# A change to a kernel

A Trainium2 kernel in raw Bass. Each change is traced through the code before it is run; then its result is given, and at the end why.

## The inputs

The reference program's inputs, by name, type and shape:

~~~text
x: float32 [256, 512]
src: int32 [4096]
dst: int32 [4096]
edge_weight: float32 [4096]
L0_gnn_weight: float32 [512, 512]
L0_gnn_bias: float32 [512]
L1_gnn_ln_gamma: float32 [512]
L1_gnn_ln_beta: float32 [512]
L1_gnn_cheb_W: float32 [5, 512, 512]
L1_gnn_cheb_b: float32 [512]
L1_gnn_lin_W: float32 [512, 512]
L1_gnn_lin_b: float32 [512]
~~~

## The kernel

This version passes the check below.

~~~python
from contextlib import ExitStack
import numpy as np
import concourse.bass as bass
import concourse.mybir as mybir
F32 = mybir.dt.float32
F32R = mybir.dt.float32r
BF16 = mybir.dt.bfloat16
I32 = mybir.dt.int32
ALU = mybir.AluOpType
ACT = mybir.ActivationFunctionType
P = 128
N = 256
NH = N // P
E = 4096
EC = E // P
D = 512
DC = D // P
K = 5
EPS = 1e-5
GRP = 8
NG = EC // GRP
NW = 1 + K + 1
LIN = NW - 1
W_SLOT = [0, 1, 0, 2, 1, 3, 0]
RAW = 2
PIECE = 2
PC = DC // PIECE
def pieces_by(engine):
    pool = {(0, 0), (0, 1), (1, 0), (1, 1)}
    out = [(s, p) for s in range(NW) for p in range(PIECE)]
    return [x for x in out if (x in pool) == (engine == "pool")]
def low_count(s, engine):
    return sum(1 for x in pieces_by(engine) if x[0] <= s)
def build(nc, x, edges, edge_w, w0, wt, cols, rows, out):
    ctx = ExitStack()
    with ctx:
        def sb(name, shape, dt, where=ctx):
            return where.enter_context(nc.sbuf_tensor(name, shape, dt))
        def sem(name):
            return ctx.enter_context(nc.semaphore(name))
        x_sb = sb("x_sb", [P, NH, D], F32)
        x1 = sb("x1", [P, NH, D], F32)
        u = sb("u", [P, NH, D], F32)
        row_bias = sb("row_bias", [P, 3, D], F32)
        col_gb = sb("col_gb", [P, 2, DC], F32)
        t32 = sb("t32", [P, DC, N], F32)
        t_hi = sb("t_hi", [P, DC, N], F32R)
        t_lo = sb("t_lo", [P, DC, N], F32R)
        raw = sb("raw", [P, RAW, DC, D], F32)
        w_hi = [sb(f"w_hi{i}", [P, DC, D], F32R) for i in range(2)]
        w_lo = [sb(f"w_lo{i}", [P, DC, D], F32R) for i in range(2)]
        sup_hi = sb("sup_hi", [P, NH, D], F32R)
        sup_lo = sb("sup_lo", [P, NH, D], F32R)
        adj = sb("adj", [P, NH, N], F32R)
        iota_i = sb("iota_i", [P, N], I32)
        iota = sb("iota", [P, N], BF16)
        eye = sb("eye", [P, P + N], F32)
        ones = sb("ones", [P, P], F32)
        ones_r = sb("ones_r", [P, 2], F32R)
        half_neg = sb("half_neg", [P, NH], F32)
        ed_i = sb("ed_i", [P, 2, EC], I32)
        ed_f = sb("ed_f", [P, 2, EC], F32)
        ew = sb("ew", [P, EC], F32)
        ew_hi = sb("ew_hi", [P, EC], F32R)
        ew_lo = sb("ew_lo", [P, EC], F32)
        x_sum = sb("x_sum", [P, NH], F32)
        x_nmean = sb("x_nmean", [P, NH], F32)
        x_sq = sb("x_sq", [P, NH], F32)
        scratch = sb("scratch", [P, D], F32)
        stats = sb("stats", [P, 2, NH, 6], F32)
        mv = sb("mv", [P, 2, NH, 2], F32)
        ve = sb("ve", [P, 2, NH], F32)
        rs = sb("rs", [P, 2, NH], F32)
        eps1 = sb("eps1", [P, NH], F32)
        deg0 = sb("deg0", [P, NH], F32)
        dn = sb("dn", [P, NH], F32)
        sup_scale = sb("sup_scale", [P, NH], F32)
        degw = sb("degw", [P, NH], F32)
        deg_not = sb("deg_not", [P, NH], F32)
        deg_safe = sb("deg_safe", [P, NH], F32)
        dpow = sb("dpow", [P, NH], F32)
        dinv = sb("dinv", [P, NH], F32)
        dinv_m2 = sb("dinv_m2", [P, NH], F32)
        edge_mem = ExitStack()
        onehot = sb("onehot", [P, EC, 2, N], BF16, edge_mem)
        wdst = sb("wdst", [P, EC, 2, N], F32R, edge_mem)
        src_r = sb("src_r", [P, 2, GRP, N], F32R, edge_mem)
        edge_mem.close()
        w_hi += [sb(f"w_hi{i}", [P, DC, D], F32R) for i in (2, 3)]
        w_lo += [sb(f"w_lo{i}", [P, DC, D], F32R) for i in (2, 3)]
        a_lo = sb("a_lo", [P, NH, N], F32)
        aw = sb("aw", [P, NH, N], F32)
        diag = sb("diag", [P, NH, P], F32)
        p32 = sb("p32", [P, NH, N], F32)
        p_hi = sb("p_hi", [P, NH, N], F32R)
        p_lo = sb("p_lo", [P, NH, N], F32R)
        b32 = sb("b32", [P, K, NH, D], F32)
        b_hi = [sb(f"b_hi{i}", [P, NH, D], F32R) for i in range(2)]
        b_lo = [sb(f"b_lo{i}", [P, NH, D], F32R) for i in range(2)]
        act_out = sb("act_out", [P, NH, D], F32)
        leaky = sb("leaky", [P, NH, D], F32)
        res = sb("res", [P, NH, D], F32)
        bank = [ctx.enter_context(nc.psum_tensor(f"bank{i}", [P, D], F32)) for i in range(8)]
        pair_a, pair_b, pair_c, pair_d = (bank[2 * i:2 * i + 2] for i in range(4))
        count_ps, agg_ps = pair_a, pair_a
        t_ps = pair_b
        sup_ps, aw_ps = pair_c, pair_d
        deg_ps, bc_ps = pair_a[0], pair_c[0]
        z_ps = {4: pair_a, 3: pair_b, 2: pair_d, 1: pair_c, 0: pair_a}
        lin_ps = pair_b
        in_edges, in_ew, in_cols, in_rows = (sem(n) for n in ("in_edges", "in_ew", "in_cols", "in_rows"))
        in_x = [sem(f"in_x{i}") for i in range(NH)]
        in_w = [sem(f"in_w{i}") for i in range(RAW)]
        out_done = sem("out_done")
        iota_made, iota_cast, eye_clear, eye_made, ones_made, onesr_made, half_made = (sem(n) for n in (
            "iota_made", "iota_cast", "eye_clear", "eye_made", "ones_made", "onesr_made", "half_made"))
        edges_cast, ew_hi_made, ew_ready = sem("edges_cast"), sem("ew_hi_made"), sem("ew_ready")
        onehots = sem("onehots")
        wdst_hi, wdst_lo = sem("wdst_hi"), sem("wdst_lo")
        srcs = sem("srcs")
        srcs_used = sem("srcs_used")
        stats_made, mv_made, u_made, ve_made, rs_made, eps1_made = (sem(n) for n in (
            "stats_made", "mv_made", "u_made", "ve_made", "rs_made", "eps1_made"))
        xb_made = sem("xb_made")
        sum_made, mean_made, sq_made = sem("sum_made"), sem("mean_made"), sem("sq_made")
        u1_made = sem("u1_made")
        whi_made, wlo_dve, wlo_pool = sem("whi_made"), sem("wlo_dve"), sem("wlo_pool")
        turned, thi_made, tlo_made = sem("turned"), sem("thi_made"), sem("tlo_made")
        counted, adj_made, deg_done, deg_copied, dn_made, sscale_made = (sem(n) for n in (
            "counted", "adj_made", "deg_done", "deg_copied", "dn_made", "sscale_made"))
        sup_done, suphi_made, suplo_made, agg_done, x1_made, x1b_made = (sem(n) for n in (
            "sup_done", "suphi_made", "suplo_made", "agg_done", "x1_made", "x1b_made"))
        xn_made, xturned, t32_made, xhi_made, xlo_made = (sem(n) for n in (
            "xn_made", "xturned", "t32_made", "xhi_made", "xlo_made"))
        aw_done, alo_made, aw_made, guard1, guard2, dpow_made, dinv_made, dinv2_made = (sem(n) for n in (
            "aw_done", "alo_made", "aw_made", "guard1", "guard2", "dpow_made", "dinv_made", "dinv2_made"))
        diag_made, bc_done, p32_made, phi_made, plo_made = (sem(n) for n in (
            "diag_made", "bc_done", "p32_made", "phi_made", "plo_made"))
        z_done = sem("z_done")
        y_done = sem("y_done")
        b32_made, bhi_made, blo_made = sem("b32_made"), sem("bhi_made"), sem("blo_made")
        b2c_made, lin_done, xl_made, g_made, leaky_made, res_made = (sem(n) for n in (
            "b2c_made", "lin_done", "xl_made", "g_made", "leaky_made", "res_made"))
        block = ctx.enter_context(nc.Block())
        @block.sync
        def _(sp):
            sp.dma_start(ed_i[:], edges).then_inc(in_edges, 16)
            for h in range(NH):
                sp.dma_start(x_sb[:, h], x[h * P:(h + 1) * P, :]).then_inc(in_x[h], 16)
            sp.dma_start(ew[:], edge_w).then_inc(in_ew, 16)
            for s in range(NW):
                src = w0 if s == 0 else wt[s - 1]
                if s >= RAW:
                    sp.wait_ge(whi_made, PIECE * (s - RAW + 1))
                    if low_count(s - RAW, "pool"):
                        sp.wait_ge(wlo_pool, low_count(s - RAW, "pool"))
                    if low_count(s - RAW, "dve"):
                        sp.wait_ge(wlo_dve, low_count(s - RAW, "dve"))
                sp.dma_start(raw[:, s % RAW], src.rearrange("(c p) f -> p c f", p=P)).then_inc(in_w[s % RAW], 16)
                if s == 0:
                    sp.dma_start(row_bias[:], rows).then_inc(in_rows, 16)
                    sp.dma_start(col_gb[:], cols).then_inc(in_cols, 16)
            for h in range(NH):
                sp.wait_ge(res_made, h + 1)
                sp.dma_start(out[h * P:(h + 1) * P, :], res[:, h]).then_inc(out_done, 16)
            sp.wait_ge(out_done, 16 * NH)
        @block.gpsimd
        def _(pool):
            nc.gpsimd.iota(iota_i[:], pattern=[[1, N]], base=0, channel_multiplier=0).then_inc(iota_made, 1)
            nc.gpsimd.memset(eye[:], 0.0).then_inc(eye_clear, 1)
            nc.gpsimd.memset(half_neg[:], -0.5).then_inc(half_made, 1)
            pool.wait_ge(eye_clear, 1)
            nc.gpsimd.affine_select(out=eye[:], in_=eye[:], compare_op=ALU.not_equal, fill=1.0, base=P,
                                    pattern=[[-1, P + N]], channel_multiplier=1).then_inc(eye_made, 1)
            nc.gpsimd.memset(ones[:], 1.0).then_inc(ones_made, 1)
            def low(n):
                s, p = pieces_by("pool")[n]
                part = slice(p * PC, (p + 1) * PC)
                slot = W_SLOT[s]
                pool.wait_ge(whi_made, PIECE * s + p + 1)
                if s == 2:
                    pool.wait_ge(sup_done, NH)
                nc.gpsimd.tensor_tensor(w_lo[slot][:, part], raw[:, s % RAW, part],
                                        w_hi[slot][:, part].bitcast(F32), ALU.subtract).then_inc(wlo_pool, 1)
            pool.wait_ge(half_made, 1)
            pool.wait_ge(ve_made, 1)
            nc.gpsimd.tensor_tensor(rs[:, 0], ve[:, 0], half_neg[:], ALU.pow).then_inc(rs_made, 1)
            low(0)
            low(1)
            pool.wait_ge(in_rows, 16)
            pool.wait_ge(u_made, NH)
            for h in range(NH):
                nc.gpsimd.tensor_tensor(x_sb[:, h], x_sb[:, h], row_bias[:, 0], ALU.add).then_inc(xb_made, 1)
            pool.wait_ge(deg_copied, 1)
            nc.gpsimd.tensor_tensor(dn[:], deg0[:], half_neg[:], ALU.pow).then_inc(dn_made, 1)
            pool.wait_ge(rs_made, 1)
            pool.wait_ge(dn_made, 1)
            nc.gpsimd.tensor_tensor(sup_scale[:], dn[:], rs[:, 0], ALU.mult).then_inc(sscale_made, 1)
            low(2)
            low(3)
            for h in range(NH):
                pool.wait_ge(ve_made, 2 + h)
                nc.gpsimd.tensor_tensor(rs[:, 1, h:h + 1], ve[:, 1, h:h + 1], half_neg[:, 0:1],
                                        ALU.pow).then_inc(rs_made, 1)
            for h in range(NH):
                pool.wait_ge(u1_made, h + 1)
                nc.gpsimd.tensor_tensor(x1[:, h], x1[:, h], row_bias[:, 2], ALU.add).then_inc(x1b_made, 1)
            pool.wait_ge(guard2, 1)
            nc.gpsimd.tensor_tensor(dpow[:], deg_safe[:], half_neg[:], ALU.pow).then_inc(dpow_made, 1)
            for h in range(NH):
                pool.wait_ge(b32_made, 2 * NH + h + 1)
                nc.gpsimd.tensor_tensor(b32[:, 0, h], b32[:, 2, h], row_bias[:, 1],
                                        ALU.subtract).then_inc(b2c_made, 1)
        @block.scalar
        def _(act):
            def high(s):
                slot = W_SLOT[s]
                act.wait_ge(in_w[s % RAW], 16 * (s // RAW + 1))
                if s == 2:
                    act.wait_ge(sup_done, NH)
                elif slot >= 2:
                    act.wait_ge(aw_done, NH)
                elif s == 4:
                    act.wait_ge(y_done, NH)
                elif s == 6:
                    act.wait_ge(z_done, 1)
                for p in range(PIECE):
                    part = slice(p * PC, (p + 1) * PC)
                    nc.scalar.activation(w_hi[slot][:, part], raw[:, s % RAW, part], ACT.Copy).then_inc(whi_made, 1)
            def src_group(g):
                act.wait_ge(onehots, GRP * (g + 1))
                if g >= 2:
                    act.wait_ge(srcs_used, g - 1)
                nc.scalar.activation(src_r[:, g % 2], onehot[:, g * GRP:(g + 1) * GRP, 0], ACT.Copy).then_inc(srcs, 1)
            def wdst_high(g):
                for c in range(g * GRP, (g + 1) * GRP):
                    act.wait_ge(onehots, c + 1)
                    nc.scalar.activation(wdst[:, c, 0], onehot[:, c, 1], ACT.Copy,
                                         scale=ew_hi[:, c:c + 1].bitcast(F32)).then_inc(wdst_hi, 1)
            for h in range(NH):
                act.wait_ge(in_x[h], 16)
                nc.scalar.activation(scratch[:], x_sb[:, h], ACT.Copy, accum_out=x_sum[:, h:h + 1]).then_inc(sum_made, 1)
                act.wait_ge(sum_made, h + 1)
            for h in range(NH):
                act.wait_ge(mean_made, h + 1)
                nc.scalar.activation(u[:, h], x_sb[:, h], ACT.Relu, bias=x_nmean[:, h:h + 1]).then_inc(u_made, 1)
            high(0)
            for h in range(NH):
                nc.scalar.activation(scratch[:], x_sb[:, h], ACT.Square, bias=x_nmean[:, h:h + 1],
                                     accum_out=x_sq[:, h:h + 1]).then_inc(sq_made, 1)
                act.wait_ge(sq_made, h + 1)
            act.wait_ge(ew_hi_made, 1)
            for i in range(2):
                act.wait_ge(turned, NH)
                nc.scalar.activation(t_hi[:, 2 * i:2 * i + 2], t_ps[i][:].rearrange("p (c n) -> p c n", c=2),
                                     ACT.Copy).then_inc(thi_made, 1)
            wdst_high(0)
            src_group(0)
            wdst_high(1)
            for h in range(NH):
                act.wait_ge(sscale_made, 1)
                act.wait_ge(sup_done, h + 1)
                nc.scalar.activation(sup_hi[:, h], sup_ps[h][:], ACT.Copy,
                                     scale=sup_scale[:, h:h + 1]).then_inc(suphi_made, 1)
            src_group(1)
            wdst_high(2)
            high(1)
            src_group(2)
            wdst_high(3)
            src_group(3)
            act.wait_ge(in_cols, 16)
            act.wait_ge(xturned, NH)
            for c in range(DC):
                nc.scalar.activation(t32[:, c], t_ps[c // 2][:, (c % 2) * N:(c % 2 + 1) * N], ACT.Identity,
                                     scale=col_gb[:, 0, c:c + 1], bias=col_gb[:, 1, c:c + 1]).then_inc(t32_made, 1)
            def b_copy(i, k):
                for h in range(NH):
                    act.wait_ge(y_done, NH * i + h + 1)
                    nc.scalar.activation(b32[:, k, h], z_ps[k][h][:], ACT.Copy).then_inc(b32_made, 1)
            high(2)
            b_copy(0, 4)
            for h in range(NH):
                act.wait_ge(aw_done, h + 1)
                nc.scalar.activation(a_lo[:, h], aw_ps[h][:, N:2 * N], ACT.Copy).then_inc(alo_made, 1)
            high(3)
            act.wait_ge(p32_made, NH)
            nc.scalar.activation(p_hi[:], p32[:], ACT.Copy).then_inc(phi_made, 1)
            high(4)
            b_copy(1, 3)
            high(5)
            high(6)
        @block.vector
        def _(dve):
            nc.vector.memset(ones_r[:].bitcast(F32), 1.0).then_inc(onesr_made, 1)
            dve.wait_ge(iota_made, 1)
            nc.vector.tensor_copy(iota[:], iota_i[:]).then_inc(iota_cast, 1)
            dve.wait_ge(in_edges, 16)
            nc.vector.tensor_copy(ed_f[:], ed_i[:]).then_inc(edges_cast, 1)
            dve.wait_ge(in_ew, 16)
            nc.vector.tensor_copy(ew_hi[:], ew[:]).then_inc(ew_hi_made, 1)
            dve.wait_ge(ew_hi_made, 1)
            nc.vector.tensor_tensor(ew_lo[:], ew[:], ew_hi[:].bitcast(F32), ALU.subtract).then_inc(ew_ready, 1)
            dve.wait_ge(edges_cast, 1)
            dve.wait_ge(iota_cast, 1)
            def onehot_loop(first, last):
                with dve.Fori(first // GRP, last // GRP) as g:
                    for j in range(GRP):
                        for side in (0, 1):
                            made = nc.vector.tensor_scalar(onehot[:, g * GRP + j, side], iota[:],
                                                           ed_f[:, side, bass.ds(g * GRP + j, 1)], None,
                                                           ALU.is_equal)
                        made.then_inc(onehots, 1)
            def wdst_low(g):
                chunks = slice(g * GRP, (g + 1) * GRP)
                dve.wait_ge(ew_ready, 1)
                dve.wait_ge(onehots, (g + 1) * GRP)
                nc.vector.tensor_tensor(wdst[:, chunks, 1], onehot[:, chunks, 1],
                                        ew_lo[:, chunks].unsqueeze(2).broadcast_to([P, GRP, N]),
                                        ALU.mult).then_inc(wdst_lo, 1)
            def low(n):
                s, p = pieces_by("dve")[n]
                part = slice(p * PC, (p + 1) * PC)
                slot = W_SLOT[s]
                dve.wait_ge(whi_made, PIECE * s + p + 1)
                nc.vector.tensor_tensor(w_lo[slot][:, part], raw[:, s % RAW, part],
                                        w_hi[slot][:, part].bitcast(F32), ALU.subtract).then_inc(wlo_dve, 1)
            for h in range(NH):
                dve.wait_ge(sum_made, h + 1)
                nc.vector.tensor_scalar(x_nmean[:, h:h + 1], x_sum[:, h:h + 1], -1.0 / D, None,
                                        ALU.mult).then_inc(mean_made, 1)
            onehot_loop(0, 3 * GRP)
            for i in range(2):
                dve.wait_ge(thi_made, i + 1)
                nc.vector.tensor_tensor(t_lo[:, 2 * i:2 * i + 2], t_ps[i][:].rearrange("p (c n) -> p c n", c=2),
                                        t_hi[:, 2 * i:2 * i + 2].bitcast(F32), ALU.subtract).then_inc(tlo_made, 1)
            dve.wait_ge(sq_made, NH)
            nc.vector.tensor_scalar(ve[:, 0], x_sq[:], 1.0 / D, EPS, ALU.mult, ALU.add).then_inc(ve_made, 1)
            onehot_loop(3 * GRP, EC)
            dve.wait_ge(eye_made, 1)
            for q in range(NH):
                dve.wait_ge(counted, 1)
                nc.vector.scalar_tensor_tensor(out=adj[:, q], in0=count_ps[q][:, 0:N], scalar=1.0,
                                               in1=eye[:, P - q * P:P - q * P + N], op0=ALU.min,
                                               op1=ALU.add).then_inc(adj_made, 1)
            dve.wait_ge(deg_done, 1)
            nc.vector.tensor_copy(deg0[:], deg_ps[:, 0:2 * NH].rearrange("p (h t) -> p h t", t=2)[:, :, 0])\
                .then_inc(deg_copied, 1)
            wdst_low(0)
            for h in range(NH):
                dve.wait_ge(suphi_made, h + 1)
                nc.vector.scalar_tensor_tensor(out=sup_lo[:, h], in0=sup_ps[h][:], scalar=sup_scale[:, h:h + 1],
                                               in1=sup_hi[:, h].bitcast(F32), op0=ALU.mult,
                                               op1=ALU.subtract).then_inc(suplo_made, 1)
            wdst_low(1)
            for h in range(NH):
                dve.wait_ge(agg_done, h + 1)
                dve.wait_ge(dn_made, 1)
                dve.wait_ge(xb_made, h + 1)
                nc.vector.scalar_tensor_tensor(out=x1[:, h], in0=agg_ps[h][:], scalar=dn[:, h:h + 1],
                                               in1=x_sb[:, h], op0=ALU.mult, op1=ALU.add).then_inc(x1_made, 1)
                dve.wait_ge(x1_made, h + 1)
                nc.vector.bn_stats(stats[:, 0, h], x1[:, h]).then_inc(stats_made, 1)
                dve.wait_ge(stats_made, 2 * h + 1)
                nc.vector.bn_aggr(mv[:, 0, h], stats[:, 0, h]).then_inc(mv_made, 1)
                dve.wait_ge(mv_made, 2 * h + 1)
                nc.vector.tensor_scalar(u[:, h], x1[:, h], mv[:, 0, h, 0:1], 0.0,
                                        ALU.subtract, ALU.max).then_inc(u1_made, 1)
                nc.vector.tensor_scalar(eps1[:, h:h + 1], mv[:, 0, h, 1:2], EPS, EPS,
                                        ALU.add, ALU.mult).then_inc(eps1_made, 1)
                dve.wait_ge(u1_made, h + 1)
                nc.vector.bn_stats(stats[:, 1, h], u[:, h]).then_inc(stats_made, 1)
                dve.wait_ge(stats_made, 2 * h + 2)
                nc.vector.bn_aggr(mv[:, 1, h], stats[:, 1, h]).then_inc(mv_made, 1)
                dve.wait_ge(mv_made, 2 * h + 2)
                dve.wait_ge(eps1_made, h + 1)
                nc.vector.tensor_scalar(ve[:, 1, h:h + 1], mv[:, 1, h, 1:2], eps1[:, h:h + 1], None,
                                        ALU.add).then_inc(ve_made, 1)
            for h in range(NH):
                dve.wait_ge(rs_made, 2 + h)
                nc.vector.tensor_scalar(u[:, h], u[:, h], mv[:, 1, h, 0:1], rs[:, 1, h:h + 1],
                                        ALU.subtract, ALU.mult).then_inc(xn_made, 1)
            for c in range(0, DC, 2):
                dve.wait_ge(t32_made, c + 2)
                if c == 0:
                    dve.wait_ge(sup_done, NH)
                nc.vector.tensor_copy(t_hi[:, c:c + 2], t32[:, c:c + 2]).then_inc(xhi_made, 1)
                dve.wait_ge(xhi_made, c // 2 + 1)
                nc.vector.tensor_tensor(t_lo[:, c:c + 2], t32[:, c:c + 2], t_hi[:, c:c + 2].bitcast(F32),
                                        ALU.subtract).then_inc(xlo_made, 1)
            def b_split(i, k):
                hi, lo = b_hi[i % 2], b_lo[i % 2]
                if k < 3:
                    for h in range(NH):
                        dve.wait_ge(y_done, NH * i + h + 1)
                        nc.vector.tensor_tensor(b32[:, k, h], z_ps[k][h][:], b32[:, k + 2, h],
                                                ALU.subtract).then_inc(b32_made, 1)
                scale = 0.5 if k == 1 else 1.0
                for h in range(NH):
                    dve.wait_ge(b32_made, NH * i + h + 1)
                    nc.vector.tensor_scalar(hi[:, h], b32[:, k, h], scale, None, ALU.mult).then_inc(bhi_made, 1)
                for h in range(NH):
                    dve.wait_ge(bhi_made, NH * i + h + 1)
                    nc.vector.scalar_tensor_tensor(out=lo[:, h], in0=b32[:, k, h], scalar=scale,
                                                   in1=hi[:, h].bitcast(F32), op0=ALU.mult,
                                                   op1=ALU.subtract).then_inc(blo_made, 1)
            wdst_low(2)
            wdst_low(3)
            low(0)
            low(1)
            for h in range(NH):
                dve.wait_ge(alo_made, h + 1)
                nc.vector.scalar_tensor_tensor(out=aw[:, h], in0=aw_ps[h][:, 0:N], scalar=1.0, in1=a_lo[:, h],
                                               op0=ALU.mult, op1=ALU.add,
                                               accum_out=degw[:, h:h + 1]).then_inc(aw_made, 1)
            dve.wait_ge(aw_made, NH)
            nc.vector.tensor_scalar(deg_not[:], degw[:], 0.0, None, ALU.is_le).then_inc(guard1, 1)
            dve.wait_ge(guard1, 1)
            nc.vector.scalar_tensor_tensor(out=deg_safe[:], in0=degw[:], scalar=0.0, in1=deg_not[:],
                                           op0=ALU.max, op1=ALU.add).then_inc(guard2, 1)
            dve.wait_ge(dpow_made, 1)
            nc.vector.scalar_tensor_tensor(out=dinv[:], in0=degw[:], scalar=0.0, in1=dpow[:],
                                           op0=ALU.is_gt, op1=ALU.mult).then_inc(dinv_made, 1)
            dve.wait_ge(dinv_made, 1)
            nc.vector.tensor_scalar(dinv_m2[:], dinv[:], -2.0, None, ALU.mult).then_inc(dinv2_made, 1)
            for h in range(NH):
                nc.vector.tensor_scalar(diag[:, h], eye[:, P:2 * P], dinv[:, h:h + 1], None,
                                        ALU.mult).then_inc(diag_made, 1)
            b_split(0, 4)
            low(2)
            low(3)
            dve.wait_ge(dinv2_made, 1)
            dve.wait_ge(bc_done, 1)
            for h in range(NH):
                nc.vector.scalar_tensor_tensor(out=p32[:, h], in0=aw[:, h], scalar=dinv_m2[:, h:h + 1],
                                               in1=bc_ps[:, 0:N], op0=ALU.mult, op1=ALU.mult).then_inc(p32_made, 1)
            dve.wait_ge(phi_made, 1)
            nc.vector.tensor_tensor(p_lo[:], p32[:], p_hi[:].bitcast(F32), ALU.subtract).then_inc(plo_made, 1)
            low(4)
            low(5)
            b_split(1, 3)
            low(6)
            low(7)
            b_split(2, 2)
            low(8)
            low(9)
            b_split(3, 1)
            xl = b32[:, 4]
            for h in range(NH):
                dve.wait_ge(lin_done, h + 1)
                dve.wait_ge(x1b_made, h + 1)
                nc.vector.tensor_tensor(xl[:, h], lin_ps[h][:], x1[:, h], ALU.add).then_inc(xl_made, 1)
            for h in range(NH):
                dve.wait_ge(y_done, NH * 4 + h + 1)
                dve.wait_ge(b2c_made, h + 1)
                nc.vector.tensor_tensor(act_out[:, h], z_ps[0][h][:], b32[:, 0, h],
                                        ALU.subtract).then_inc(g_made, 1)
                dve.wait_ge(g_made, h + 1)
                nc.vector.scalar_tensor_tensor(out=leaky[:, h], in0=act_out[:, h], scalar=0.01,
                                               in1=act_out[:, h], op0=ALU.mult, op1=ALU.max).then_inc(leaky_made, 1)
                dve.wait_ge(leaky_made, h + 1)
                dve.wait_ge(xl_made, h + 1)
                nc.vector.tensor_tensor(res[:, h], leaky[:, h], xl[:, h], ALU.add).then_inc(res_made, 1)
        @block.tensor
        def _(pe):
            def count_chunk(c, first, last):
                for q in range(NH):
                    mm = nc.tensor.matmul(count_ps[q][:, 0:N], onehot[:, c, 1, q * P:(q + 1) * P],
                                          onehot[:, c, 0], start=first, stop=last)
                return mm
            def count_group(g, first=False, last=False):
                for j in range(GRP):
                    pe.wait_ge(onehots, g * GRP + j + 1)
                    mm = count_chunk(g * GRP + j, first and j == 0, last and j == GRP - 1)
                return mm
            count_group(0, first=True)
            pe.wait_ge(eye_made, 1)
            for h in range(NH):
                pe.wait_ge(u_made, h + 1)
                for c in range(DC):
                    mm = nc.tensor.transpose(t_ps[c // 2][:, (c % 2) * N + h * P:(c % 2) * N + (h + 1) * P],
                                             u[:, h, c * P:(c + 1) * P], eye[:, P:2 * P])
                mm.then_inc(turned, 1)
            with pe.Fori(1, NG - 1) as g:
                count_group(g)
            def low_wait(s):
                if low_count(s, "pool"):
                    pe.wait_ge(wlo_pool, low_count(s, "pool"))
                if low_count(s, "dve"):
                    pe.wait_ge(wlo_dve, low_count(s, "dve"))
            def times_weight(ps, s, h, terms, first, last):
                slot = W_SLOT[s]
                for n, (a, w) in enumerate(terms):
                    for c in range(DC):
                        mm = nc.tensor.matmul(ps[h][:], (t_hi, t_lo)[a][:, c, h * P:(h + 1) * P],
                                              (w_hi, w_lo)[w][slot][:, c],
                                              start=first and n == 0 and c == 0,
                                              stop=last and n == len(terms) - 1 and c == DC - 1)
                return mm
            pe.wait_ge(thi_made, 2)
            pe.wait_ge(whi_made, PIECE)
            for h in range(NH):
                times_weight(sup_ps, 0, h, [(0, 0)], True, False)
            pe.wait_ge(tlo_made, 2)
            for h in range(NH):
                times_weight(sup_ps, 0, h, [(1, 0)], False, False)
            count_group(NG - 1, last=True).then_inc(counted, 1)
            low_wait(0)
            for h in range(NH):
                times_weight(sup_ps, 0, h, [(0, 1)], False, True).then_inc(sup_done, 1)
            pe.wait_ge(adj_made, NH)
            pe.wait_ge(onesr_made, 1)
            for h in range(NH):
                for q in range(NH):
                    mm = nc.tensor.matmul(deg_ps[:, 2 * h:2 * h + 2], adj[:, q, h * P:(h + 1) * P], ones_r[:],
                                          start=q == 0, stop=q == NH - 1)
            mm.then_inc(deg_done, 1)
            def weighted(g):
                pe.wait_ge(srcs, g + 1)
                pe.wait_ge(wdst_lo, g + 1)
                for j in range(GRP):
                    c = g * GRP + j
                    pe.wait_ge(wdst_hi, c + 1)
                    for m in range(NH):
                        mm = nc.tensor.matmul(aw_ps[m][:], src_r[:, g % 2, j, m * P:(m + 1) * P],
                                              wdst[:, c].rearrange("p t n -> p (t n)"),
                                              start=c == 0, stop=c == EC - 1)
                        if c == EC - 1:
                            mm.then_inc(aw_done, 1)
                if c < EC - 1:
                    mm.then_inc(srcs_used, 1)
            weighted(0)
            pe.wait_ge(deg_copied, 1)
            for h in range(NH):
                for part, made, tile in ((0, suphi_made, sup_hi), (1, suplo_made, sup_lo)):
                    for q in range(NH):
                        pe.wait_ge(made, q + 1)
                        mm = nc.tensor.matmul(agg_ps[h][:], adj[:, q, h * P:(h + 1) * P], tile[:, q],
                                              start=part == 0 and q == 0, stop=part == 1 and q == NH - 1)
                mm.then_inc(agg_done, 1)
            weighted(1)
            for h in range(NH):
                pe.wait_ge(xn_made, h + 1)
                pe.wait_ge(tlo_made, 2)
                for c in range(DC):
                    mm = nc.tensor.transpose(t_ps[c // 2][:, (c % 2) * N + h * P:(c % 2) * N + (h + 1) * P],
                                             u[:, h, c * P:(c + 1) * P], eye[:, P:2 * P])
                mm.then_inc(xturned, 1)
            def z_term(s, ps, closes):
                pe.wait_ge(whi_made, PIECE * (s + 1))
                for h in range(NH):
                    times_weight(ps, s, h, [(0, 0), (1, 0)], True, False)
                low_wait(s)
                for h in range(NH):
                    mm = times_weight(ps, s, h, [(0, 1)], False, closes is not None)
                    if closes is not None:
                        mm.then_inc(closes, 1)
                    elif h == NH - 1:
                        mm.then_inc(z_done, 1)
            def propagate(i, k):
                hi, lo = b_hi[(i - 1) % 2], b_lo[(i - 1) % 2]
                for h in range(NH):
                    for n, (pt, bt, made) in enumerate(((p_hi, hi, bhi_made), (p_lo, hi, bhi_made),
                                                        (p_hi, lo, blo_made))):
                        for m in range(NH):
                            pe.wait_ge(made, NH * (i - 1) + m + 1)
                            mm = nc.tensor.matmul(z_ps[k][h][:], pt[:, m, h * P:(h + 1) * P], bt[:, m],
                                                  start=False, stop=n == 2 and m == NH - 1)
                    mm.then_inc(y_done, 1)
            pe.wait_ge(xlo_made, 2)
            pe.wait_ge(x1_made, NH)
            z_term(1, z_ps[4], y_done)
            weighted(2)
            weighted(3)
            z_term(2, z_ps[3], None)
            pe.wait_ge(ones_made, 1)
            pe.wait_ge(diag_made, NH)
            nc.tensor.matmul(bc_ps[:, 0:N], ones[:], diag[:].rearrange("p h n -> p (h n)"), start=True,
                             stop=True).then_inc(bc_done, 1)
            z_term(3, z_ps[2], None)
            pe.wait_ge(plo_made, 1)
            propagate(1, 3)
            z_term(4, z_ps[1], None)
            propagate(2, 2)
            z_term(5, z_ps[0], None)
            propagate(3, 1)
            z_term(6, lin_ps, lin_done)
            propagate(4, 0)
def kernel(x, src, dst, edge_weight, L0_gnn_weight, L0_gnn_bias, L1_gnn_ln_gamma, L1_gnn_ln_beta,
           L1_gnn_cheb_W, L1_gnn_cheb_b, L1_gnn_lin_W, L1_gnn_lin_b):
    import concourse.bacc as bacc
    from concourse.bass_utils import run_bass_kernel_spmd
    a = {k: np.asarray(v) for k, v in locals().items() if k not in ("bacc", "run_bass_kernel_spmd")}
    cheb = a["L1_gnn_cheb_W"]
    arrays = {
        "x": a["x"],
        "edges": np.stack([a["src"].reshape(P, EC), a["dst"].reshape(P, EC)], axis=1),
        "edge_w": a["edge_weight"].reshape(P, EC),
        "w0": a["L0_gnn_weight"],
        "wt": np.stack([cheb[k].T for k in range(K - 1, -1, -1)] + [a["L1_gnn_lin_W"].T]),
        "cols": np.stack([a[n].reshape(DC, P).T for n in ("L1_gnn_ln_gamma", "L1_gnn_ln_beta")], axis=1),
        "rows": np.broadcast_to(np.stack([a["L0_gnn_bias"], a["L1_gnn_cheb_b"], a["L1_gnn_lin_b"]]), (P, 3, D)),
    }
    arrays = {n: np.ascontiguousarray(v) for n, v in arrays.items()}
    nc = bacc.Bacc("TRN2", target_bir_lowering=False, num_devices=1)
    aps = [nc.dram_tensor(n, v.shape, mybir.dt.from_np(v.dtype), kind="ExternalInput").ap()
           for n, v in arrays.items()]
    aps.append(nc.dram_tensor("out", (N, D), F32, kind="ExternalOutput").ap())
    build(nc, *aps)
    return run_bass_kernel_spmd(nc, [arrays], core_ids=[0]).results[0]["out"]
~~~

## The check

Each version is built for the chip and then run in the instruction-level simulator with its race detector on. The run must end, and the outputs must be finite and agree with the reference within bounds. A version can fail by a data race, a semaphore race, a deadlock, NaN or inf, wrong values, a read of memory that it has not written, or a refusal by the build. The simulator fills memory that was never written with NaN and refuses most reads of bytes that still belong to an earlier tile.

## Change 1, to the kernel above

~~~diff
--- before.py
+++ after.py
@@ -83,7 +83,7 @@
         dinv_m2 = sb("dinv_m2", [P, NH], F32)
         edge_mem = ExitStack()
         onehot = sb("onehot", [P, EC, 2, N], BF16, edge_mem)
-        wdst = sb("wdst", [P, EC, 2, N], F32R, edge_mem)
+        wdst_r = sb("wdst_r", [P, EC, 2, N], F32R, edge_mem)
         src_r = sb("src_r", [P, 2, GRP, N], F32R, edge_mem)
         edge_mem.close()
         w_hi += [sb(f"w_hi{i}", [P, DC, D], F32R) for i in (2, 3)]
@@ -182,13 +182,19 @@
                     pool.wait_ge(sup_done, NH)
                 nc.gpsimd.tensor_tensor(w_lo[slot][:, part], raw[:, s % RAW, part],
                                         w_hi[slot][:, part].bitcast(F32), ALU.subtract).then_inc(wlo_pool, 1)
+            def src_group(g):
+                pool.wait_ge(onehots, GRP * (g + 1))
+                if g >= 2:
+                    pool.wait_ge(srcs_used, g - 1)
+                nc.gpsimd.tensor_copy(src_r[:, g % 2], onehot[:, g * GRP:(g + 1) * GRP, 0]).then_inc(srcs, 1)
+            low(0)
+            low(1)
             pool.wait_ge(half_made, 1)
             pool.wait_ge(ve_made, 1)
             nc.gpsimd.tensor_tensor(rs[:, 0], ve[:, 0], half_neg[:], ALU.pow).then_inc(rs_made, 1)
-            low(0)
-            low(1)
+            src_group(0)
             pool.wait_ge(in_rows, 16)
-            pool.wait_ge(u_made, NH)
+            pool.wait_ge(sq_made, NH)
             for h in range(NH):
                 nc.gpsimd.tensor_tensor(x_sb[:, h], x_sb[:, h], row_bias[:, 0], ALU.add).then_inc(xb_made, 1)
             pool.wait_ge(deg_copied, 1)
@@ -196,12 +202,13 @@
             pool.wait_ge(rs_made, 1)
             pool.wait_ge(dn_made, 1)
             nc.gpsimd.tensor_tensor(sup_scale[:], dn[:], rs[:, 0], ALU.mult).then_inc(sscale_made, 1)
+            src_group(1)
             low(2)
             low(3)
-            for h in range(NH):
-                pool.wait_ge(ve_made, 2 + h)
-                nc.gpsimd.tensor_tensor(rs[:, 1, h:h + 1], ve[:, 1, h:h + 1], half_neg[:, 0:1],
-                                        ALU.pow).then_inc(rs_made, 1)
+            src_group(2)
+            src_group(3)
+            pool.wait_ge(ve_made, 2)
+            nc.gpsimd.tensor_tensor(rs[:, 1], ve[:, 1], half_neg[:], ALU.pow).then_inc(rs_made, 1)
             for h in range(NH):
                 pool.wait_ge(u1_made, h + 1)
                 nc.gpsimd.tensor_tensor(x1[:, h], x1[:, h], row_bias[:, 2], ALU.add).then_inc(x1b_made, 1)
@@ -227,16 +234,17 @@
                 for p in range(PIECE):
                     part = slice(p * PC, (p + 1) * PC)
                     nc.scalar.activation(w_hi[slot][:, part], raw[:, s % RAW, part], ACT.Copy).then_inc(whi_made, 1)
-            def src_group(g):
-                act.wait_ge(onehots, GRP * (g + 1))
-                if g >= 2:
-                    act.wait_ge(srcs_used, g - 1)
-                nc.scalar.activation(src_r[:, g % 2], onehot[:, g * GRP:(g + 1) * GRP, 0], ACT.Copy).then_inc(srcs, 1)
-            def wdst_high(g):
+            def wdst(g, part):
+                scale, made = ((ew_hi[:].bitcast(F32), wdst_hi), (ew_lo[:], wdst_lo))[part]
+                act.wait_ge(ew_ready, 1)
                 for c in range(g * GRP, (g + 1) * GRP):
                     act.wait_ge(onehots, c + 1)
-                    nc.scalar.activation(wdst[:, c, 0], onehot[:, c, 1], ACT.Copy,
-                                         scale=ew_hi[:, c:c + 1].bitcast(F32)).then_inc(wdst_hi, 1)
+                    last = nc.scalar.activation(wdst_r[:, c, part], onehot[:, c, 1], ACT.Copy,
+                                                scale=scale[:, c:c + 1])
+                    if part == 0:
+                        last.then_inc(made, 1)
+                if part == 1:
+                    last.then_inc(made, 1)
             for h in range(NH):
                 act.wait_ge(in_x[h], 16)
                 nc.scalar.activation(scratch[:], x_sb[:, h], ACT.Copy, accum_out=x_sum[:, h:h + 1]).then_inc(sum_made, 1)
@@ -249,25 +257,21 @@
                 nc.scalar.activation(scratch[:], x_sb[:, h], ACT.Square, bias=x_nmean[:, h:h + 1],
                                      accum_out=x_sq[:, h:h + 1]).then_inc(sq_made, 1)
                 act.wait_ge(sq_made, h + 1)
-            act.wait_ge(ew_hi_made, 1)
             for i in range(2):
                 act.wait_ge(turned, NH)
                 nc.scalar.activation(t_hi[:, 2 * i:2 * i + 2], t_ps[i][:].rearrange("p (c n) -> p c n", c=2),
                                      ACT.Copy).then_inc(thi_made, 1)
-            wdst_high(0)
-            src_group(0)
-            wdst_high(1)
+            wdst(0, 0)
+            high(1)
+            wdst(1, 0)
             for h in range(NH):
                 act.wait_ge(sscale_made, 1)
                 act.wait_ge(sup_done, h + 1)
                 nc.scalar.activation(sup_hi[:, h], sup_ps[h][:], ACT.Copy,
                                      scale=sup_scale[:, h:h + 1]).then_inc(suphi_made, 1)
-            src_group(1)
-            wdst_high(2)
-            high(1)
-            src_group(2)
-            wdst_high(3)
-            src_group(3)
+            wdst(2, 0)
+            wdst(2, 1)
+            wdst(3, 0)
             act.wait_ge(in_cols, 16)
             act.wait_ge(xturned, NH)
             for c in range(DC):
@@ -296,25 +300,19 @@
             nc.vector.tensor_copy(iota[:], iota_i[:]).then_inc(iota_cast, 1)
             dve.wait_ge(in_edges, 16)
             nc.vector.tensor_copy(ed_f[:], ed_i[:]).then_inc(edges_cast, 1)
-            dve.wait_ge(in_ew, 16)
-            nc.vector.tensor_copy(ew_hi[:], ew[:]).then_inc(ew_hi_made, 1)
-            dve.wait_ge(ew_hi_made, 1)
-            nc.vector.tensor_tensor(ew_lo[:], ew[:], ew_hi[:].bitcast(F32), ALU.subtract).then_inc(ew_ready, 1)
             dve.wait_ge(edges_cast, 1)
             dve.wait_ge(iota_cast, 1)
-            def onehot_loop(first, last):
-                with dve.Fori(first // GRP, last // GRP) as g:
-                    for j in range(GRP):
-                        for side in (0, 1):
-                            made = nc.vector.tensor_scalar(onehot[:, g * GRP + j, side], iota[:],
-                                                           ed_f[:, side, bass.ds(g * GRP + j, 1)], None,
-                                                           ALU.is_equal)
-                        made.then_inc(onehots, 1)
+            def onehot_chunks(first, count):
+                for j in range(count):
+                    for side in (0, 1):
+                        made = nc.vector.tensor_scalar(onehot[:, first + j, side], iota[:],
+                                                       ed_f[:, side, bass.ds(first + j, 1)], None, ALU.is_equal)
+                    made.then_inc(onehots, 1)
             def wdst_low(g):
                 chunks = slice(g * GRP, (g + 1) * GRP)
                 dve.wait_ge(ew_ready, 1)
                 dve.wait_ge(onehots, (g + 1) * GRP)
-                nc.vector.tensor_tensor(wdst[:, chunks, 1], onehot[:, chunks, 1],
+                nc.vector.tensor_tensor(wdst_r[:, chunks, 1], onehot[:, chunks, 1],
                                         ew_lo[:, chunks].unsqueeze(2).broadcast_to([P, GRP, N]),
                                         ALU.mult).then_inc(wdst_lo, 1)
             def low(n):
@@ -324,18 +322,24 @@
                 dve.wait_ge(whi_made, PIECE * s + p + 1)
                 nc.vector.tensor_tensor(w_lo[slot][:, part], raw[:, s % RAW, part],
                                         w_hi[slot][:, part].bitcast(F32), ALU.subtract).then_inc(wlo_dve, 1)
+            onehot_chunks(0, GRP)
+            dve.wait_ge(in_ew, 16)
+            nc.vector.tensor_copy(ew_hi[:], ew[:]).then_inc(ew_hi_made, 1)
+            dve.wait_ge(ew_hi_made, 1)
+            nc.vector.tensor_tensor(ew_lo[:], ew[:], ew_hi[:].bitcast(F32), ALU.subtract).then_inc(ew_ready, 1)
             for h in range(NH):
                 dve.wait_ge(sum_made, h + 1)
                 nc.vector.tensor_scalar(x_nmean[:, h:h + 1], x_sum[:, h:h + 1], -1.0 / D, None,
                                         ALU.mult).then_inc(mean_made, 1)
-            onehot_loop(0, 3 * GRP)
+            body = (EC - GRP) // 2
+            with dve.Fori(0, 2) as i:
+                onehot_chunks(i * body + GRP, body)
+            dve.wait_ge(sq_made, NH)
+            nc.vector.tensor_scalar(ve[:, 0], x_sq[:], 1.0 / D, EPS, ALU.mult, ALU.add).then_inc(ve_made, 1)
             for i in range(2):
                 dve.wait_ge(thi_made, i + 1)
                 nc.vector.tensor_tensor(t_lo[:, 2 * i:2 * i + 2], t_ps[i][:].rearrange("p (c n) -> p c n", c=2),
                                         t_hi[:, 2 * i:2 * i + 2].bitcast(F32), ALU.subtract).then_inc(tlo_made, 1)
-            dve.wait_ge(sq_made, NH)
-            nc.vector.tensor_scalar(ve[:, 0], x_sq[:], 1.0 / D, EPS, ALU.mult, ALU.add).then_inc(ve_made, 1)
-            onehot_loop(3 * GRP, EC)
             dve.wait_ge(eye_made, 1)
             for q in range(NH):
                 dve.wait_ge(counted, 1)
@@ -358,27 +362,31 @@
                 dve.wait_ge(xb_made, h + 1)
                 nc.vector.scalar_tensor_tensor(out=x1[:, h], in0=agg_ps[h][:], scalar=dn[:, h:h + 1],
                                                in1=x_sb[:, h], op0=ALU.mult, op1=ALU.add).then_inc(x1_made, 1)
+            for h in range(NH):
                 dve.wait_ge(x1_made, h + 1)
                 nc.vector.bn_stats(stats[:, 0, h], x1[:, h]).then_inc(stats_made, 1)
-                dve.wait_ge(stats_made, 2 * h + 1)
+            for h in range(NH):
+                dve.wait_ge(stats_made, h + 1)
                 nc.vector.bn_aggr(mv[:, 0, h], stats[:, 0, h]).then_inc(mv_made, 1)
-                dve.wait_ge(mv_made, 2 * h + 1)
+            for h in range(NH):
+                dve.wait_ge(mv_made, h + 1)
                 nc.vector.tensor_scalar(u[:, h], x1[:, h], mv[:, 0, h, 0:1], 0.0,
                                         ALU.subtract, ALU.max).then_inc(u1_made, 1)
-                nc.vector.tensor_scalar(eps1[:, h:h + 1], mv[:, 0, h, 1:2], EPS, EPS,
-                                        ALU.add, ALU.mult).then_inc(eps1_made, 1)
+            nc.vector.tensor_scalar(eps1[:], mv[:, 0, :, 1], EPS, EPS, ALU.add, ALU.mult).then_inc(eps1_made, 1)
+            for h in range(NH):
                 dve.wait_ge(u1_made, h + 1)
                 nc.vector.bn_stats(stats[:, 1, h], u[:, h]).then_inc(stats_made, 1)
-                dve.wait_ge(stats_made, 2 * h + 2)
+            for h in range(NH):
+                dve.wait_ge(stats_made, NH + h + 1)
                 nc.vector.bn_aggr(mv[:, 1, h], stats[:, 1, h]).then_inc(mv_made, 1)
-                dve.wait_ge(mv_made, 2 * h + 2)
-                dve.wait_ge(eps1_made, h + 1)
-                nc.vector.tensor_scalar(ve[:, 1, h:h + 1], mv[:, 1, h, 1:2], eps1[:, h:h + 1], None,
-                                        ALU.add).then_inc(ve_made, 1)
-            for h in range(NH):
-                dve.wait_ge(rs_made, 2 + h)
+            dve.wait_ge(mv_made, 2 * NH)
+            dve.wait_ge(eps1_made, 1)
+            nc.vector.tensor_tensor(ve[:, 1], mv[:, 1, :, 1], eps1[:], ALU.add).then_inc(ve_made, 1)
+            for h in range(NH):
+                dve.wait_ge(rs_made, 2)
                 nc.vector.tensor_scalar(u[:, h], u[:, h], mv[:, 1, h, 0:1], rs[:, 1, h:h + 1],
                                         ALU.subtract, ALU.mult).then_inc(xn_made, 1)
+            wdst_low(3)
             for c in range(0, DC, 2):
                 dve.wait_ge(t32_made, c + 2)
                 if c == 0:
@@ -403,8 +411,6 @@
                     nc.vector.scalar_tensor_tensor(out=lo[:, h], in0=b32[:, k, h], scalar=scale,
                                                    in1=hi[:, h].bitcast(F32), op0=ALU.mult,
                                                    op1=ALU.subtract).then_inc(blo_made, 1)
-            wdst_low(2)
-            wdst_low(3)
             low(0)
             low(1)
             for h in range(NH):
@@ -500,13 +506,13 @@
             pe.wait_ge(whi_made, PIECE)
             for h in range(NH):
                 times_weight(sup_ps, 0, h, [(0, 0)], True, False)
+            low_wait(0)
+            for h in range(NH):
+                times_weight(sup_ps, 0, h, [(0, 1)], False, False)
+            count_group(NG - 1, last=True).then_inc(counted, 1)
             pe.wait_ge(tlo_made, 2)
             for h in range(NH):
-                times_weight(sup_ps, 0, h, [(1, 0)], False, False)
-            count_group(NG - 1, last=True).then_inc(counted, 1)
-            low_wait(0)
-            for h in range(NH):
-                times_weight(sup_ps, 0, h, [(0, 1)], False, True).then_inc(sup_done, 1)
+                times_weight(sup_ps, 0, h, [(1, 0)], False, True).then_inc(sup_done, 1)
             pe.wait_ge(adj_made, NH)
             pe.wait_ge(onesr_made, 1)
             for h in range(NH):
@@ -522,7 +528,7 @@
                     pe.wait_ge(wdst_hi, c + 1)
                     for m in range(NH):
                         mm = nc.tensor.matmul(aw_ps[m][:], src_r[:, g % 2, j, m * P:(m + 1) * P],
-                                              wdst[:, c].rearrange("p t n -> p (t n)"),
+                                              wdst_r[:, c].rearrange("p t n -> p (t n)"),
                                               start=c == 0, stop=c == EC - 1)
                         if c == EC - 1:
                             mm.then_inc(aw_done, 1)
@@ -538,6 +544,7 @@
                                               start=part == 0 and q == 0, stop=part == 1 and q == NH - 1)
                 mm.then_inc(agg_done, 1)
             weighted(1)
+            weighted(2)
             for h in range(NH):
                 pe.wait_ge(xn_made, h + 1)
                 pe.wait_ge(tlo_made, 2)
@@ -569,7 +576,6 @@
             pe.wait_ge(xlo_made, 2)
             pe.wait_ge(x1_made, NH)
             z_term(1, z_ps[4], y_done)
-            weighted(2)
             weighted(3)
             z_term(2, z_ps[3], None)
             pe.wait_ge(ones_made, 1)
~~~

### Trace

1. Hunks in order.
- `wdst` buffer renamed `wdst_r`, same shape and dtype.
- Pool: gains `src_group` (`tensor_copy` BF16 to F32R, `srcs`, `srcs_used`). `low(0)`, `low(1)` move ahead of the first `pow`. The `x_sb` bias add waits on `sq_made` instead of `u_made`. `rs[:, 1]` is made by one `pow` after `ve_made` 2.
- Act: `src_group` and `wdst_high` go, `wdst(g, part)` arrives with `wdst_hi` or `wdst_lo`. The order is now `wdst(0,0)`, `high(1)`, `wdst(1,0)`, sup_hi, `wdst(2,0)`, `wdst(2,1)`, `wdst(3,0)`.
- Vector: one-hots become 8 static chunks plus `Fori(0, 2)` of 12. The `ew_hi`/`ew_lo` work moves later. `ve[:, 0]` precedes `t_lo`. The layer-norm loops are split by stage. `wdst_low(3)` moves to after `xn_made`, and `wdst_low(2)` is gone.
- Tensor: w_lo terms of sup come before the t_lo terms, `counted` between them, and `weighted(2)` precedes the second transposes.

2. Names. The closure `wdst` on Act does not hide the buffer, since every buffer use is `wdst_r`: Act's write, `wdst_low` and the PE matmul. Inside `wdst`, `scale` is a local AP, and `scale[:, c:c + 1]` is a [P, 1] F32 operand. Legal.

3. One-hot coverage. Chunks 0..7 are static. `body = (32 - 8) // 2 = 12`; trip i=0 covers 8..19 and i=1 covers 20..31. `onehots` ends at 32, and each increment follows both sides of its chunk. PE still waits `g * GRP + j + 1`, so the first, middle and last chunks are all matched.

4. `src_group` on Pool: both operands are in SBUF, so Pool may touch them. g=0 waits `onehots` 8, g=1 waits 16, g=2 waits 24 and `srcs_used` 1, g=3 waits 32 and `srcs_used` 2. Buffer `g % 2` is therefore free before it is overwritten. `srcs` has one incrementing engine, so PE's `g + 1` names the group.

5. Could Pool's bias add overtake Act's readers of `x_sb`? Relu and Square both read it. `pool.wait_ge(sq_made, NH)` comes after both Squares, and Act waits on each `sq_made`. The Relus are ahead on Act's strict FIFO queue, so the readers are covered.

6. Is there a cycle around the early work? Pool `low(0)` needs `whi_made` 1, from `high(0)`, which needs `mean_made`, which follows the 8 static chunks on Vector. Vector's `ve[:, 0]` needs `sq_made` only. `t_lo` needs `thi_made`, which needs `turned`, which needs `u_made`. PE's `low_wait(0)` needs `wlo_pool` 2, already ahead in Pool. `counted` needs 32 chunks. `sup_done` needs `tlo_made` 2. No cycle.

7. Middle of the run. Pool `low(2)` needs `whi_made` 3: `high(1)` now sits before sup_hi, behind `wdst(0,0)`. Pool `src_group(3)` needs `weighted(1)`, which needs agg, `srcs` 2, `wdst_lo` 2 and `wdst_hi` 16. Vector's x1 needs `agg_done`, `xb_made`. `ve_made` 2 then releases Pool, `rs_made` 2 releases xn. `weighted(2)` needs Act's `wdst(2, ...)`, which waits on none of that. Progress holds.

8. Layer-norm counters. `stats_made` runs 1, 2 for layer 0 and 3, 4 for `NH + h + 1`. `mv_made` waits use h + 1, then 2·NH = 4. `eps1` is one [P, 2] write, waited at 1. `ve[:, 1]` is [P, 2] from `mv[:, 1, :, 1]`. `rs_made` 2 comes after both columns of `rs[:, 1]`. Pool rewrites `x1[:, h]` after `u1_made` h + 1, whose instruction is behind `bn_stats` of the same half with completed waits.

9. PSUM. sup uses pair_c: `start=True` only on the first (0, 0) term, `stop` now on the (1, 0) term that carries `sup_done`. Count uses pair_a, so inserting it between does not touch sup's bits. The `first_mm` clear covers one bank by quadrants, as the Trainium skill's PSUM page states; pair_c and pair_d are separate banks.

10. Reused edge memory. Per partition, `onehot` is 32 KiB, `wdst_r` 64, `src_r` 16. The later tiles start with 32 KiB of weights, then 11 KiB up to `b32`; `b32[:, 4]` lies at 27..31 KiB into `wdst_r`. A chunk is 2 KiB, so that is chunks 13 to 15, group 1. `b_copy(0, 4)` waits `y_done`, after `weighted(1)` on PE. PE's readers are done.

11. Who increments `wdst_lo`? Vector: `wdst_low(0)`, `wdst_low(1)`, `wdst_low(3)`, one each. Act: `wdst(2, 1)`, `last.then_inc(made, 1)` with `made = wdst_lo`. Two engines on one counter, and PE reads it as a group number: `pe.wait_ge(wdst_lo, g + 1)`. Does something order the Act increment between Vector's second and third?

12. Wait for 2, in `weighted(1)`. It is meant to see low(0) and low(1). Act's path to `wdst(2, 1)` is `sscale_made`, `sup_done`, `wdst(2, 0)`, with waits on `ew_ready` and `onehots` up to 24. None depends on `wdst_low(1)`. Vector reaches `wdst_low(1)` after sup_lo. So low(0) plus Act's increment gives 2 with `wdst_r[:, 8:16, 1]` unfinished. Timing probably favours Vector: one instruction of 2048 elements, against sixteen activations. No semaphore enforces that.

13. Wait for 3, in `weighted(2)`. It should mean Act finished group 2's low part. Vector's `wdst_low(3)` follows `rs_made` 2, which leads back through Pool `src_group(3)` to `srcs_used` 2, that is `weighted(1)`. Act's `wdst(2, 1)` is nowhere on that path. Vector's 0, 1, 3 also reach 3, leaving `wdst_r[:, 16:24, 1]` possibly unwritten. PE's `wdst_hi` 24 wait covers `wdst(2, 0)` only; the later `wdst(2, 1)` is not covered. The wait for 4 is sound, since all four are needed.

14. Contrast inside the kernel: the `w_lo` pieces use `wlo_pool` and `wlo_dve`, one counter per engine. `wdst_hi` stays Act only, in group order. `wdst_lo` alone is shared.

15. Weighing. Allocation, operands, PSUM groups and progress close. The fault is `wdst_lo`: waits for 2 and 3 can be met by different sets of increments from Act and Vector. This is a property of the ordering and does not depend on a particular run's timing, so a race detector should report it even if the simulated times deliver the right values. The unordered writes of `wdst_r` against PE's reads are the same fault seen as a data race; the semaphore form should be met first. The forecast is a semaphore race on `wdst_lo`.

Verdict before the run: it fails with a semaphore race (chance of passing: 6 in 100).

### Result

The version failed with a semaphore race.

~~~text
SemaphoreRace: Activation (I-234) increments semaphore 121:wdst_lo from 2 to 3 and is not ordered after PE (I-1109)'s wait for it >= 1, which can be met by DVE (I-661) (incremented it to 1) and also by this update: on hardware the wait may pass after either.
~~~

## Trying a fix

Steps 11 to 13 found this. PE (I-1109)'s wait for `wdst_lo` >= 1 counts DVE (I-661), while Activation (I-234), the update from 2 to 3, is group 2's `wdst(2, 1)`. A repair needs one counter per engine, with PE's waits renumbered.

~~~diff
--- before.py
+++ after.py
@@ -117,5 +117,5 @@
         edges_cast, ew_hi_made, ew_ready = sem("edges_cast"), sem("ew_hi_made"), sem("ew_ready")
         onehots = sem("onehots")
-        wdst_hi, wdst_lo = sem("wdst_hi"), sem("wdst_lo")
+        wdst_hi, wdst_lo, wdst_lo_act = sem("wdst_hi"), sem("wdst_lo"), sem("wdst_lo_act")
         srcs = sem("srcs")
         srcs_used = sem("srcs_used")
@@ -236,5 +236,5 @@
                     nc.scalar.activation(w_hi[slot][:, part], raw[:, s % RAW, part], ACT.Copy).then_inc(whi_made, 1)
             def wdst(g, part):
-                scale, made = ((ew_hi[:].bitcast(F32), wdst_hi), (ew_lo[:], wdst_lo))[part]
+                scale, made = ((ew_hi[:].bitcast(F32), wdst_hi), (ew_lo[:], wdst_lo_act))[part]
                 act.wait_ge(ew_ready, 1)
                 for c in range(g * GRP, (g + 1) * GRP):
@@ -523,5 +523,8 @@
             def weighted(g):
                 pe.wait_ge(srcs, g + 1)
-                pe.wait_ge(wdst_lo, g + 1)
+                if g == 2:
+                    pe.wait_ge(wdst_lo_act, 1)
+                else:
+                    pe.wait_ge(wdst_lo, min(g + 1, NG - 1))
                 for j in range(GRP):
                     c = g * GRP + j
~~~

`wdst_lo` now rises only on Vector, to 1, 2 and 3 for groups 0, 1 and 3, and each later increment follows the counted ones. `wdst_lo_act` rises once, after group 2's low part. PE waits for 1, 2, the Act counter and 3, so no wait exceeds its total and no cycle appears. One more semaphore is needed. The remaining risk is a second fault in the reordered layer norm or the bias add behind `sq_made`; the orders recounted there hold. Chance of passing: 88 in 100.

The patched version passed the check.

The pass confirms that PE's four waits have ordered counts; the patched version was not run on a chip. The patch cures the fault and gives up no overlap. Two corrections to the cause: steps 12 and 13 find fault only with the waits for 2 and 3 and do not test the reported one for 1 in `weighted(0)`, and "needs one counter per engine" is too strong, since an added order would also do. No other printed place needs mending.

## Why change 1 failed

For a wait for at least a count, an uncounted increment is safe when it is ordered after the wait, or after the increments that the wait counted. The message demands such an order, and the code gives none for Activation. Before the change only Vector incremented `wdst_lo`, in group order.

For the wait for 1, Activation reaches `wdst(2, 1)` through `sscale_made`, hence `deg_copied`, and `sup_done`. Vector increments `deg_copied` just before `wdst_low(0)`, so Activation's increment is ordered neither after `wdst_low(0)` nor after the wait in `weighted(0)`.

A chip could be harmed: the Trainium skill's overview says that engines synchronize only through semaphores, so PE could read unfinished `wdst_r` bytes. Whether timing would allow it is not run.

The trace in hindsight. The verdict was right. Step 11 decided it by listing who increments `wdst_lo`; steps 12 and 13 hold in saying that Activation's path has no tie to Vector's groups.

Step 15 is short by one: "waits for 2 and 3 can be met by different sets" should read 1, 2 and 3. Step 12 began at 2 without testing `weighted(0)`.

Step 14 is false where it says "`wdst_lo` alone is shared". `b32_made` is also incremented by two engines: Activation in `b_copy` (1 to 4) and Vector in `b_split` for k < 3 (from 5 on). That sharing is ordered, because Vector waits for `b32_made` 4 in `b_split(1, 3)` before its own first increment. Two engines on one counter are therefore not a fault by themselves; the missing order is.

Recounted and sound: 12 chunks per trip, `wdst_hi` 24 for group 2, `b32[:, 4]` at 27 to 31 KiB into `wdst_r`, the 2048-element low instruction.

The first run shows that the checker reports the shared counter first. The data race of step 15 stems from this counter, and the patched version passes without another fault showing.

To carry over. When part of a staged job moves to another engine but keeps the old completion semaphore, list every increment of that counter and test each wait value, the lowest included, for whether the new engine's increment could meet it before the intended group is finished.
